# A change to a kernel

A Trainium2 kernel in raw Bass. Each change is traced through the code before it is run; then its result is given, and at the end why.

## The inputs

The reference program's inputs, by name, type and shape:

~~~text
L0_attn_x: float32 [4, 1024, 512]
L0_attn_Wq: float32 [512, 512]
L0_attn_Wk: float32 [512, 512]
L0_attn_Wv: float32 [512, 512]
L0_attn_Wo: float32 [512, 512]
L0_attn_rms_w: float32 [512]
L0_ffn_W_syn: float32 [2048, 512]
L0_ffn_b_syn: float32 [2048]
L0_ffn_W_out: float32 [512, 2048]
L0_ffn_b_out: float32 [512]
L0_ffn_gamma: float32 [512]
L0_ffn_beta: float32 [512]
~~~

## The kernel

This version passes the check below. Parts that the changes do not touch are left out, as marked.

~~~python
from contextlib import ExitStack
import concourse.bass as bass
from concourse import mybir
F32 = mybir.dt.float32
F16 = mybir.dt.float16
BF16 = mybir.dt.bfloat16
I32 = mybir.dt.int32
ALU = mybir.AluOpType
ACT = mybir.ActivationFunctionType
AX = mybir.AxisListType
P = 128
E = 512
H, DH = 16, 32
HG = H // 4
N = 2048
KB = E // P
NB = N // P
TOPK = max(1, int(N * (1.0 - 0.9)))
NT = 32
CHUNKS = 8
RING = 5
XS = 256.0
# ... lines 23 to 25 left out
LN_EPS = 1e-5
RANKS = 32
AIM = 19.5
# ... lines 29 to 34 left out
def build(nc, x, Wq, Wk, Wv, Wo, rms_w, W_syn, b_syn, W_out, b_out, gamma, beta,
          t_rot, t_dmask, t_qdec, t_kdec, t_rc, t_keep, t_ident, t_iota, out):
    ctx = ExitStack()
    with ctx:
        def sb(name, shape, dt):
            return ctx.enter_context(nc.sbuf_tensor(name, shape, dt))[:]
# ... lines 41 to 52 left out
        rc = sb("rc", [P, CHUNKS, HG], F32)
# ... lines 54 to 81 left out
        hl = sb("hl", [P, 2, N], F16)
        xrn = sb("xrn", [P, RING, 2, E], F32)
        xr, xn = xrn[:, :, 0, :], xrn[:, :, 1, :]
# ... lines 85 to 87 left out
        aT = pair_a[:, 0:E].rearrange("p (g c) -> p g c", g=HG)
        sq = pair_a[:, E:2 * E].rearrange("p (g c) -> p g c", g=HG)
        weighed = [Pr[:, 0], Pr[:, 1], aT, sq]
        state = sb("state", [P, P], F32)
# ... lines 92 to 97 stand in the diff
        st6 = sb("st6", [P, 2, 6], F32)
        seed6 = sb("seed6", [P, 4, 6], F32)
        c = sb("c", [P, 64], F32)
        names = {}
        def col(name, n=1):
            k = names.setdefault(name, sum(m for m in widths.values()))
            widths.setdefault(name, n)
            return c[:, k:k + n]
        widths = {}
        mv, ve, r256, nm = col("mv", 2), col("ve"), col("r256"), col("nm")
        mvD, veD, rD = col("mvD", 2), col("veD"), col("rD")
# ... lines 109 to 117 stand in the diff
        tops = col("tops", 5)
        step_up, mant, att_factor, wo_back = col("step_up"), col("mant"), col("att_factor"), col("wo_back")
        failed = fail.bitcast(BF16)[:, 0:1]
        failint = sb("failint", [P, 1], I32)
        pc = sb("pc", [P, 64], F32)
        rmsw = sb("rmsw", [P, KB], F32)
        syn_thr, out_thr = (pc[:, 21:22], pc[:, 22:23]), (pc[:, 46:47], pc[:, 47:48])
        bs16 = cand[:, 1, 0:N // P]
# ... lines 126 to 140 left out
        p_ffn, p_wo = pb("p_ffn"), pb("p_wo")
# ... lines 142 to 148 left out
        S = {k: sem(k) for k in (
            *(f"{w}_loaded{q}" for w in ("syn", "out") for q in range(4)), *(f"qkv_loaded{m}" for m in range(3)),
            "synT0", "synT2", "syn_flip", "syn_flat1", "syn_flat3", "x_flip", *(f"outT{q}" for q in range(4)),
            "ident_loaded", "ident16_ready", "rot_loaded", "b_loaded", "bb_loaded", "rows_loaded", "tables_loaded", "dmask_loaded", "wo_loaded", "constants",
            "qkv_abs", "row_ready", "row_top", "row_all", "qkv_scale", "qkv_whi0", "qkv_whi1", "qkv_whi2", "qkv_wlo",
            "bsyn_max", "bout_ready", "syn_abs", "syn_absv", "syn_sum", "syn_thr", "syn_sign", "syn_tern",
# ... lines 155 to 169 left out
        def wait(eng, name, tile, per, n):
            value = tile.n * per + n
            if value <= 0:
                return
            eng.wait_ge(S[name], value)
        def apart(eng):
            eng.sem_inc(S["passed"], 1)
        def slot(ring, t):
            return ring[:, t.n % RING, :]
# ... lines 179 to 181 left out
        def net(d):
            return slot(xn, d) if d.n >= NT - 3 else y
# ... lines 184 to 187 left out
        T28, T29, T30, T31 = Tile(NT // 2 - 2, 0), Tile(NT // 2 - 2, 1), Tile(NT // 2 - 1, 0), Tile(NT // 2 - 1, 1)
# ... lines 189 to 312 left out
        def _(act):
            def sums(w, parts):
                for q in parts:
# ... lines 316 to 321 left out
                    nc.scalar.activation(signs_b, (out_in if w == "out" else syn_in)[q], ACT.Abs,
                                         accum_out=pc[:, n:n + 1]).then_inc(S[f"{w}_abs"], 1)
# ... lines 324 to 326 left out
            def qkv_sums(m):
# ... lines 328 to 330 left out
                nc.scalar.activation(signs_b, qkv_in[:, m].rearrange("p b d -> p (b d)"), ACT.Abs,
                                     accum_out=pc[:, 24 + m:25 + m]).then_inc(S["qkv_abs"], 1)
            def qkv_high(m):
                act.wait_ge(S["qkv_scale"], m + 1)
                nc.scalar.activation(wqkv[:, 0, :, m * E:(m + 1) * E], qkv_in[:, m], ACT.Copy,
                                     scale=pc[:, 36 + m:37 + m]).then_inc(S[f"qkv_whi{m}"], 1)
            def wo_rows():
                act.wait_ge(S["wo_scaled"], KB)
                act.wait_ge(S["syn_flip"], 4)
                nc.scalar.activation(signs_b, wo_in.rearrange("p b n -> p (b n)"), ACT.Abs,
                                     accum_out=pc[:, 57:58]).then_inc(S["wo_abs"], 1)
# ... lines 342 to 346 left out
            def attention_high(u):
# ... lines 348 to 351 left out
                nc.scalar.activation(ahl[:, 0], aT, ACT.Copy).then_inc(S["ah_ready"], 1)
# ... lines 353 to 358 left out
            def out_mean():
                act.wait_ge(S["out_sum"], 1)
                nc.scalar.activation(pc[:, 8:12], rowsums["out"], ACT.Copy, scale=1.0 / (N * E),
                                     accum_out=scale_out).then_inc(S["out_mean"], 1)
            def qkv_out(b, m):
                wait(act, "qkv_done", b, 3, m + 1)
                if m == 0:
                    wait(act, "kv_done", b, 1, -1)
                    wait(act, "vd_ready", b, 1, -1)
# ... lines 368 to 373 stand in the diff
                if a.n == 4:
                    act.wait_ge(S["outT1"], 16)
                nc.scalar.activation(slot(xn, a), slot(xr, a), ACT.Identity, scale=r256,
                                     bias=nm).then_inc(S["xn_ready"], 1)
# ... lines 378 to 380 left out
                nc.scalar.activation(xhl[:, 0, :], slot(xr, a), ACT.Identity, scale=r256,
                                     bias=nm).then_inc(S["xh_ready"], 1)
            def qk_high(b):
                for m in range(2):
                    wait(act, "rot_step", b, 4, 4)
                    wait(act, "kST" if m else "qST", b, 16, 0)
                    nc.scalar.activation(qks[:, m, 0], qk[:, b.par, m * E:(m + 1) * E], ACT.Copy).then_inc(S["qk_hi"], 1)
            def syn_flat(q):
                for g in range(4):
                    act.wait_ge(S["syn_flip"], 2 * q - 2 + g + 1)
                    nc.scalar.activation(wsynT[:, 4 * q + g].rearrange("p k t -> p (k t)"), flips[q][g],
                                         ACT.Copy).then_inc(S["syn_flat3"], 1)
# ... lines 393 to 428 left out
            def first_count(t):
                wait(act, "guess_ready", t, 1, 1)
                wait(act, "z_out", t, 4, 4)
                wait(act, "av_done", t, 1, 0)
                nc.scalar.activation(unused, z[:, t.par, :], ACT.Sign, bias=nt0, accum_out=s1).then_inc(S["sum1"], 1)
            def second_count(t):
                wait(act, "nt_step", t, 5, 2)
                nc.scalar.activation(unused, z[:, t.par, :], ACT.Sign, bias=nt1, accum_out=s2).then_inc(S["sum2"], 1)
            def third_count(t):
                wait(act, "nt_step", t, 5, 5)
# ... lines 439 to 442 left out
                nc.scalar.activation(dst, z[:, t.par, :], ACT.Sign, bias=nt2, scale=BELOW,
                                     accum_out=s3).then_inc(S["sum3"], 1)
            def hidden_high(u, src):
# ... lines 446 to 449 left out
                nc.scalar.activation(hl[:, 0, :], src, ACT.Copy).then_inc(S["hi_ready"], 1)
            def out_normalised(d):
                wait(act, "yst", d, 4, 4)
                nc.scalar.activation(net(d), net(d), ACT.Identity, scale=rD, bias=mrD).then_inc(S["yn_ready"], 1)
            def attention_out(t):
                wait(act, "av_done", t, 1, 1)
                wait(act, "al_ready", t, 1, 0)
                nc.scalar.activation(aT, heads_out, ACT.Copy).then_inc(S["aT_ready"], 1)
                wait(act, "ss_done", t, 1, 0)
# ... lines 459 to 469 stand in the diff
                wait(act, "xT_ready", Tile(1, 0), 16, 16)
                sign("out", out_in[3][:, N // 2:N], halves_3[1], out_thr[1])
                sign("out", out_in[3], out_t[3], out_thr[0])
                attention_out(t)
                qk_high(Tile(0, 1))
                act.wait_ge(S["out_tern2"], 1)
                sign("out", out_in[0], signs_b, out_thr[1])
                act.wait_ge(S["outT2"], 16)
# ... lines 478 to 492 stand in the diff
                sign("out", out_in[1], out_t[1], out_thr[0])
                normalised(a)
                attention_out(t)
                qk_high(b)
            def step(act, i, p):
                a, b, t, u, d = (stage(i, p, k) for k in (2, 1, 0, -1, -2))
                if t.n == 0:
                    first_step()
                    return
# ... lines 502 to 524 stand in the diff
                wait(act, "ffn_done", T31, 1, 0)
# ... lines 526 to 545 stand in the diff
            last_steps()
        @block.gpsimd
        def _(pool):
            nc.gpsimd.memset(mhalf, -0.5).then_inc(S["constants"], 1)
            nc.gpsimd.memset(half, 0.5).then_inc(S["constants"], 1)
# ... lines 551 to 557 stand in the diff
                wait(pool, "xn_ready", a, 1, 1)
                wait(pool, "xh_ready", a, 1, 1)
                nc.gpsimd.tensor_tensor(xhl[:, 1, :], slot(xn, a), xhl[:, 0, :], ALU.subtract).then_inc(S["xl_ready"], 1)
            def biases(a):
                wait(pool, "xl_ready", a, 1, 1)
                nc.gpsimd.tensor_tensor(slot(xn, a), slot(xn, a), boutx, ALU.add).then_inc(S["xnb_ready"], 1)
                nc.gpsimd.tensor_tensor(slot(xr, a), slot(xr, a), bet, ALU.add).then_inc(S["beta_added"], 1)
            def rotary(b):
                wait(pool, "qkv_out", b, 3, 2)
                trig = rot[:, b.n % CHUNKS]
                q4 = qk[:, b.par, :].rearrange("p (h a e) -> p h a e", a=2, e=16)
# ... lines 569 to 576 left out
            def rotary_added(b):
# ... lines 578 to 580 left out
                nc.gpsimd.tensor_tensor(q4[:, :, :, 0:8], q4[:, :, :, 0:8], r4, ALU.add).then_inc(S["rot_step"], 1)
            def qk_low(b):
                for m in range(2):
                    wait(pool, "qk_hi", b, 2, m + 1)
                    nc.gpsimd.tensor_tensor(qks[:, m, 1], qk[:, b.par, m * E:(m + 1) * E], qks[:, m, 0],
                                            ALU.subtract).then_inc(S["qk_lo"], 1)
            def q_joined(t):
                wait(pool, "qST", t, 16, 16)
                wait(pool, "inter_done", t, 1, -1)
                nc.gpsimd.tensor_tensor(qTd, qkT[:, 0, 0], qkT[:, 0, 1], ALU.add).then_inc(S["qT_joined"], 1)
# ... lines 591 to 597 stand in the diff
                pool.wait_ge(S["rot_loaded"], 16)
# ... lines 599 to 610 left out
                nc.gpsimd.tensor_tensor(pc[:, 55:56], pc[:, 52:53], half, ALU.pow).then_inc(S["spread_root"], 1)
# ... lines 612 to 614 left out
            def hidden_low(u, src):
                wait(pool, "hi_ready", u, 1, 1)
                wait(pool, "loT", u, 16, 0)
                nc.gpsimd.tensor_tensor(hl[:, 1, :], src, hl[:, 0, :], ALU.subtract).then_inc(S["lo_ready"], 1)
            def attention_low(u):
                wait(pool, "ah_ready", u, 1, 1)
                wait(pool, "w_out", u, 1, 2 if u.n < NT - 1 else 1)
                nc.gpsimd.tensor_tensor(ahl[:, 1], aT, ahl[:, 0], ALU.subtract).then_inc(S["al_ready"], 1)
            def out_root(d):
                wait(pool, "yst", d, 4, 3)
                nc.gpsimd.tensor_tensor(rD, veD, mhalf, ALU.pow).then_inc(S["rD_ready"], 1)
            def squares_added(t):
                wait(pool, "sq_ready", t, 1, 1)
                nc.gpsimd.tensor_tensor(sq[:, 0:2, :], sq[:, 0:2, :], sq[:, 2:4, :], ALU.add).then_inc(S["sq_sum"], 1)
                wait(pool, "sq_sum", t, 2, 1)
                nc.gpsimd.tensor_tensor(sq[:, 0, :], sq[:, 0, :], sq[:, 1, :], ALU.add).then_inc(S["sq_sum"], 1)
            def out_scaled(d):
                wait(pool, "yn_ready", d, 1, 1)
                nc.gpsimd.tensor_tensor(net(d), net(d), gam, ALU.mult).then_inc(S["yg_ready"], 1)
            def out_added(d):
                wait(pool, "yg_ready", d, 1, 1)
                wait(pool, "att_added", d, 1, 1)
                if d.n < NT - 3:
                    wait(pool, "out_stored", d, 16, 0)
                nc.gpsimd.tensor_tensor(final(d), net(d), slot(xr, d), ALU.add).then_inc(S["out_ready"], 1)
            def out_threshold():
                pool.wait_ge(S["out_mean"], 1)
                nc.gpsimd.tensor_scalar(out_thr[0], scale_out, 1e-8, 0.5, ALU.add, ALU.mult).then_inc(S["out_thr"], 1)
                pool.wait_ge(S["out_thr"], 1)
                nc.gpsimd.tensor_scalar(out_thr[1], out_thr[0], -1.0, 1.0, ALU.mult, ALU.mult).then_inc(S["out_thr"], 1)
            def step(pool, i, p):
# ... lines 646 to 648 left out
                wait(pool, "qkv_out", t, 3, 3)
                wait(pool, "kv_done", t, 1, 0)
                if t.n == 0:
                    pool.wait_ge(S["tables_loaded"], 5 * 16)
# ... lines 653 to 669 stand in the diff
                if u:
                    hidden_low(u, z[:, u.par, :])
# ... lines 672 to 677 stand in the diff
                    rotary_added(b)
                    wait(pool, "fail_ready", t, 1, 1)
                if a:
                    low_half(a)
                if d:
                    out_root(d)
                if t.n == 0:
# ... lines 685 to 687 left out
                    nc.gpsimd.tensor_scalar(boutx, boutx, XS, 1.0, ALU.mult, ALU.mult).then_inc(S["bout_ready"], 1)
                    pool.wait_ge(S["bout_ready"], 1)
# ... lines 690 to 696 stand in the diff
                    squares_added(t)
                    if b.n < NT - 1:
                        rotary_added(b)
                if d and b.n < NT - 1:
# ... lines 701 to 703 left out
            def last_steps():
                root_of_squares(T30)
                wait(pool, "h_ready", T30, 1, 1)
                out_scaled(T28)
                out_added(T28)
                q_joined(T31)
                attention_low(T30)
                hidden_low(T30, z[:, 0, :])
                squares_added(T31)
                root_of_squares(T31)
                pool.wait_ge(S["hq_ready"], 1)
                attention_low(T31)
                out_root(T29)
                out_scaled(T29)
                out_added(T29)
                out_root(T30)
                out_scaled(T30)
                out_added(T30)
                out_root(T31)
# ... lines 723 to 726 left out
        def _(pe):
            after = {(1, 0): ("qkv_out", 2), (1, 1): ("qkv_out", 3), (0, 3): ("qkv_out", 6), (0, 4): ("qkv_out", 5),
                     (1, 3): ("z_out", 4), (1, 4): ("z_out", 3)}
            def row_flipped(k):
# ... lines 731 to 736 left out
                nc.tensor.transpose(p_ffn[0:1, at:at + P], pc[:, c0:c0 + 1], ident).then_inc(S["row_ready"], 1)
# ... lines 738 to 768 left out
            def projection(b, n, between=None):
# ... lines 770 to 793 left out
                bank = proj[(b.par + (n if n < 3 else 3 + turn(b, n - 3))) % 2]
                for m, (k, w) in enumerate(pairs):
# ... lines 796 to 799 left out
                    last = nc.tensor.matmul(bank, xT[:, b.par, k, :], w, start=m == 0, stop=m == len(pairs) - 1)
                last.then_inc(S["qkv_done" if n < 3 else "z_done"], 1)
# ... lines 802 to 808 stand in the diff
                row_spread(0)
# ... lines 810 to 1020 left out
        def _(dve):
            done = [0]
            def then(ins):
                done[0] += 1
                ins.then_inc(S["seed"], 1)
                dve.wait_ge(S["seed"], done[0])
# ... lines 1027 to 1037 left out
            def qkv_factor(m):
                dve.wait_ge(S["row_all"], m + 1)
                bound, pow_, scale = pc[:, 27 + m:28 + m], pc[:, 33 + m:34 + m], pc[:, 36 + m:37 + m]
# ... lines 1041 to 1079 left out
            def biases():
                dve.wait_ge(S["b_loaded"], 16)
                then(nc.vector.tensor_reduce(pc[:, 40:41], bs16, AX.X, ALU.max))
                then(nc.vector.tensor_reduce(pc[:, 42:43], bs16, AX.X, ALU.min))
                then(nc.vector.tensor_scalar(pc[:, 42:43], pc[:, 42:43], -1.0, None, ALU.mult))
                nc.vector.tensor_tensor(pc[:, 40:41], pc[:, 40:41], pc[:, 42:43], ALU.max).then_inc(S["bsyn_max"], 1)
# ... lines 1086 to 1092 left out
            def syn_weights():
# ... lines 1094 to 1098 left out
                then(nc.vector.tensor_scalar(pc[:, 42:43], pc[:, 42:43], 1e-30, None, ALU.max))
                pow2(pc[:, 43:44], pc[:, 42:43])
                then(nc.vector.reciprocal(pc[:, 44:45], pc[:, 43:44]))
                nc.vector.tensor_scalar(pc[:, 44:45], pc[:, 44:45], 16384.0, None, ALU.mult).then_inc(S["gb_scale"], 1)
                dve.wait_ge(S["gb_scale"], 1)
                then(nc.vector.scalar_tensor_tensor(gs, scale_syn, 0.5 / XS, pc[:, 44:45], ALU.mult, ALU.mult))
# ... lines 1105 to 1107 left out
                    nc.vector.tensor_copy(wsynT[:, 4 + g].rearrange("p k t -> p (k t)"),
                                          flips[1][g]).then_inc(S["syn_flat1"], 1)
# ... lines 1110 to 1119 stand in the diff
            def z_chunk(b, n):
                wait(dve, "z_done", b, 4, turn(b, n) + 1)
                if n == 0:
                    wait(dve, "lo_ready", b, 1, -1)
                nc.vector.scalar_tensor_tensor(z[:, b.par, n * 512:(n + 1) * 512], proj[(b.par + 3 + turn(b, n)) % 2], gs,
                                               gb[:, n * 512:(n + 1) * 512], ALU.mult, ALU.add).then_inc(S["z_out"], 1)
# ... lines 1126 to 1128 left out
            def prologue():
# ... lines 1130 to 1143 left out
                dve.wait_ge(S["tables_loaded"], 5 * 16)
                dve.wait_ge(S["gb_ready"], 1)
                for n in (0, 1, 3, 2):
                    z_chunk(first, n)
                    wait(dve, "z_out", first, 4, turn(first, n) + 1)
                    then(nc.vector.bn_stats(seed6[:, n, :], z[:, 0, n * 512:(n + 1) * 512]))
                    if n == 3:
                        row_topped(4)
                then(nc.vector.bn_aggr(pc[:, 50:52], seed6))
# ... lines 1153 to 1159 stand in the diff
                wo_factor()
            def wo_high():
                dve.wait_ge(S["wo_factor"], 1)
                nc.vector.tensor_scalar(wo[:, 0], wo_in, pc[:, 58:59], None, ALU.mult).then_inc(S["wo_high"], 1)
            def wo_low():
                dve.wait_ge(S["wo_high"], 1)
                dve.wait_ge(S["wo_factor"], 1)
                nc.vector.scalar_tensor_tensor(wo[:, 1], wo_in, pc[:, 58:59], wo[:, 0], ALU.mult,
                                               ALU.subtract).then_inc(S["wo_low"], 1)
            def ternary_of_signs(q, n):
                dve.wait_ge(S["out_sign"], n)
                if q < 3:
                    nc.vector.tensor_tensor(out_t[q], out_t[q], signs_b, ALU.add).then_inc(S[f"out_tern{q}"], 1)
                else:
                    for l in range(2):
                        part = out_t[q][:, l * N // 2:(l + 1) * N // 2]
                        nc.vector.tensor_tensor(part, part, halves_3[l], ALU.add).then_inc(S["out_tern3"], 1)
# ... lines 1177 to 1200 left out
            def attention_normalised(u):
                wait(dve, "factors_spread", u, 1, 1)
                wait(dve, "aT_ready", u, 1, 1)
                spread = p_wo[:, P:2 * P].unsqueeze(1).to_broadcast([P, HG, P])
                nc.vector.scalar_tensor_tensor(aT, spread, AS, aT, ALU.mult, ALU.mult).then_inc(S["an_ready"], 1)
            def segments(t, k):
                wait(dve, "w_out", t, 1, 1)
                wait(dve, "top_step", t, 12, 0)
                for n in range(4 * k, 4 * k + 4):
                    nc.vector.max(cand[:, 0, 8 * n:8 * n + 8], masked[:, n * SEG:(n + 1) * SEG]).then_inc(S["seg_done"], 1)
            def flags(u, counted):
                wait(dve, "fail_all", u, 1, 1)
# ... lines 1213 to 1219 stand in the diff
                wait(dve, "ss_done", u, 1, 1)
                nc.vector.tensor_scalar(veR, sbank[0][:, 0:1], 1.0 / E, LN_EPS, ALU.mult, ALU.add).then_inc(S["veR_ready"], 1)
            def threshold(u):
                wait(dve, "fail_count", u, 1, 1)
                missed = dve.value_load(failint[0:1, 0:1])
                with dve.If(missed > 0):
                    wait(dve, "seg_done", u, 16, 16)
                    nc.vector.tensor_copy(masked, z[:, u.par, :]).then_inc(S["general"], 1)
                    with dve.Fori(0, TOPK // 8) as r:
# ... lines 1229 to 1238 left out
                    nc.vector.tensor_copy(val, fb8[:, TOPK % 8 - 1:TOPK % 8]).then_inc(S["general"], 1)
# ... lines 1240 to 1242 left out
                nc.vector.tensor_scalar(thr, val, 0.0, None, ALU.max).then_inc(S["thr_ready"], 1)
            def next_guess(u):
                nc.vector.tensor_scalar(vq, val, -0.25, None, ALU.mult).then_inc(S["guess_step"], 1)
                wait(dve, "guess_step", u, 1, 1)
                nc.vector.scalar_tensor_tensor(nt0, nt0, 0.75, vq, ALU.mult, ALU.add).then_inc(S["guess_ready"], 1)
            def hidden(u, dst):
# ... lines 1249 to 1266 stand in the diff
                if d.n < NT - 3:
# ... lines 1268 to 1287 stand in the diff
                wait(dve, "sum3", t, 1, 1)
                nc.vector.tensor_scalar(rank, s3, -0.5, TOPK - N / 2, ALU.mult, ALU.add).then_inc(S["top_step"], 1)
                wait(dve, "seg_done", t, 16, 16)
                nc.vector.tensor_reduce(m8, cand[:, 0, :].rearrange("p (s k) -> p s k", k=8)[:, :, 7], AX.X,
                                        ALU.max).then_inc(S["top_step"], 1)
                for r in range(RANKS // 8):
                    if r == 2 and between:
                        between()
                    nc.vector.max(top[:, 8 * r:8 * r + 8], cand[:, r % 2, :]).then_inc(S["top_step"], 1)
                    if r < RANKS // 8 - 1:
                        wait(dve, "top_step", t, 12, 3 + 2 * r)
                        nc.vector.match_replace(cand[:, (r + 1) % 2, :], top[:, 8 * r:8 * r + 8], cand[:, r % 2, :],
                                                -BIG).then_inc(S["top_step"], 1)
                        wait(dve, "top_step", t, 12, 4 + 2 * r)
                wait(dve, "top_step", t, 12, 9)
# ... lines 1303 to 1324 stand in the diff
                dve.wait_ge(S["dmask_loaded"], 16)
                probs(t, 0)
                probs(t, 1)
                z_chunk(b, 0)
# ... lines 1329 to 1332 left out
                z_chunk(b, 1)
                segments(t, 3)
                ternary_of_signs(3, 5)
                selection(t)
# ... lines 1337 to 1349 stand in the diff
                segments(t, 2)
# ... lines 1351 to 1354 left out
                z_chunk(b, 0)
                probs(t, 2)
                dve.wait_ge(S["out_mean"], 1)
                then(nc.vector.scalar_tensor_tensor(so, scale_out, 0.5 * XS / 16384.0, pc[:, 43:44], ALU.mult,
# ... lines 1359 to 1365 left out
            def step(dve, i, p):
# ... lines 1367 to 1370 left out
                z_chunk(t, 3)
# ... lines 1372 to 1377 left out
                hidden(u, z[:, u.par, :])
# ... lines 1379 to 1408 stand in the diff
                segments(t, 3)
                selection(t)
                z_chunk(b, 2)
# ... lines 1412 to 1415 left out
            def last_low(q):
                dve.wait_ge(S["hq_high"], q + 1)
                nc.vector.tensor_tensor(hT[:, NB + 4 * q:NB + 4 * q + 4, :].rearrange("p b t -> p (b t)"), h_flips[q],
                                        hT[:, 4 * q:4 * q + 4, :].rearrange("p b t -> p (b t)"),
                                        ALU.subtract).then_inc(S["hq_low"], 1)
            def last_steps():
                z_chunk(T31, 3)
                flags(T30, p_wo[0:1, 0:1])
                state_moved(T30)
                mean_square(T30)
                threshold(T30)
# ... lines 1427 to 1437 stand in the diff
                probs(T31, 1)
# ... lines 1439 to 1442 left out
                attention_added(T30)
                segments(T31, 2)
# ... lines 1445 to 1467 stand in the diff
                wait(dve, "xnb_ready", T31, 1, 1)
                for l in range(2):
                    part = last[:, l * E // 2:(l + 1) * E // 2]
                    wait(dve, "ffn_done", T31, 1, l + 1)
                    nc.vector.scalar_tensor_tensor(part, half_ffn[l], so, part, ALU.mult, ALU.add).then_inc(S["y_ready"], 1)
                    wait(dve, "y_ready", T31, 1, l + 1)
                    nc.vector.bn_stats(st6[:, l, :], part).then_inc(S["half_stat"], 1)
                dve.wait_ge(S["half_stat"], 2)
                nc.vector.bn_aggr(mvD, st6).then_inc(S["yst"], 2)
                wait(dve, "yst", T31, 4, 2)
                nc.vector.tensor_scalar(veD, mvD[:, 1:2], LN_EPS * XS * XS, None, ALU.add).then_inc(S["yst"], 1)
                wait(dve, "yst", T31, 4, 3)
                nc.vector.scalar_tensor_tensor(last, last, mvD[:, 0:1], gam, ALU.subtract, ALU.mult).then_inc(S["t_ready"], 1)
                dve.wait_ge(S["t_ready"], 1)
                wait(dve, "rD_ready", T31, 1, 1)
                wait(dve, "att_added", T31, 1, 1)
                nc.vector.scalar_tensor_tensor(last, last, rD, slot(xr, T31), ALU.mult, ALU.add).then_inc(S["out_ready"], 1)
# ... lines 1485 to 1489 left out
def tables():
# ... lines 1491 to 1506 left out
    rc = keep[:, :, None] * np.repeat(rg.T ** 128.0, DH, axis=0)[:, None, :]
# ... lines 1508 to 1533 left out
~~~

## The check

Each version is built for the chip and then run in the instruction-level simulator with its race detector on. The run must end, and the outputs must be finite and agree with the reference within bounds. A version can fail by a data race, a semaphore race, a deadlock, NaN or inf, wrong values, a read of memory that it has not written, or a refusal by the build. The simulator fills memory that was never written with NaN and refuses most reads of bytes that still belong to an earlier tile.

## Change 1, to the kernel above

~~~diff
--- before.py
+++ after.py
@@ -92,6 +92,7 @@
         kvs = sb("kvs", [P, P], F32)
         pair_b = sb("pair_b", [P, 2 * E], F32)
         y, o = pair_b[:, 0:E], pair_b[:, E:2 * E]
+        dump_x, dump_y = sb("dump_x", [P, E], BF16), sb("dump_y", [P, E], BF16)
         cand = sb("cand", [P, 2, SEGS * 8], F32)
         top = sb("top", [P, RANKS], F32)
         sel = sb("sel", [P, RANKS], F32)
@@ -109,9 +110,12 @@
         mrD = col("mrD")
         veR, rstdR = col("veR"), col("rstdR")
         mhalf, half = col("mhalf"), col("half")
+        xsum, xmean, xvar, eps_x = (col(k) for k in ("xsum", "xmean", "xvar", "eps_x"))
+        ysum, ymean, yvar, eps_y = (col(k) for k in ("ysum", "ymean", "yvar", "eps_y"))
+        none_left, crowded = col("none_left"), col("crowded")
         nt0, nt1, pre, nt2, t2 = (col(k) for k in ("nt0", "nt1", "pre", "nt2", "t2"))
         s1, s2, s3, rank, val, m8, fail, thr = (col(k) for k in ("s1", "s2", "s3", "rank", "val", "m8", "fail", "thr"))
-        ndh, off, vq = col("ndh"), col("off"), col("vq")
+        ndh, noff, vq = col("ndh"), col("noff"), col("vq")
         gs, so, ppp = col("gs"), col("so"), col("ppp")
         scale_syn, scale_out = col("scale_syn"), col("scale_out")
         fb8 = col("fb8", 8)
@@ -368,6 +372,52 @@
                 dst = qk[:, b.par, m * E:(m + 1) * E] if m < 2 else v[:, b.par, :]
                 nc.scalar.activation(dst, proj[(b.par + m) % 2], ACT.Copy,
                                      scale=QS / (WS * XS)).then_inc(S["qkv_out"], 1)
+            def row_stats(a):
+                act.wait_ge(S[f"x_loaded{a.par}"], a.half * 16 + 16)
+                nc.scalar.activation(dump_x, slot(xr, a), ACT.Copy, accum_out=xsum).then_inc(S["ln_stat"], 1)
+                wait(act, "ln_stat", a, 4, 1)
+                nc.scalar.activation(xmean, xsum, ACT.Copy, scale=-1.0 / E).then_inc(S["ln_stat"], 1)
+                wait(act, "ln_stat", a, 4, 2)
+                nc.scalar.activation(dump_x, slot(xr, a), ACT.Square, bias=xmean, accum_out=xvar).then_inc(S["ln_stat"], 1)
+                wait(act, "ln_stat", a, 4, 3)
+                nc.scalar.activation(ve, xvar, ACT.Identity, scale=1.0 / (E * XS * XS), bias=eps_x).then_inc(S["ln_stat"], 1)
+            def row_shift(a):
+                wait(act, "r256_ready", a, 1, 1)
+                nc.scalar.activation(nm, xmean, ACT.Copy, scale=r256).then_inc(S["nm_ready"], 1)
+            def out_stats(d):
+                wait(act, "y_ready", d, 1, 1)
+                nc.scalar.activation(ymean, ysum, ACT.Copy, scale=-1.0 / E).then_inc(S["yst"], 1)
+                wait(act, "yst", d, 4, 1)
+                nc.scalar.activation(dump_y, net(d), ACT.Square, bias=ymean, accum_out=yvar).then_inc(S["yst"], 1)
+                wait(act, "yst", d, 4, 2)
+                nc.scalar.activation(veD, yvar, ACT.Identity, scale=1.0 / E, bias=eps_y).then_inc(S["yst"], 1)
+            def out_shift(d):
+                wait(act, "rD_ready", d, 1, 1)
+                nc.scalar.activation(mrD, ymean, ACT.Copy, scale=rD).then_inc(S["yst"], 1)
+            def state_scaled(t):
+                wait(act, "state_ready", t, 1, 0)
+                if t.n == 0:
+                    act.wait_ge(S["constants"], 7)
+                    act.wait_ge(S["tables_loaded"], 5 * 16)
+                for g in range(HG):
+                    head = slice(g * DH, (g + 1) * DH)
+                    nc.scalar.activation(kvs[:, head], state[:, head], ACT.Copy,
+                                         scale=rc[:, t.n % CHUNKS, g:g + 1]).then_inc(S["kvs_ready"], 1)
+            def search_begun(t):
+                wait(act, "guess_ready", t, 1, 1)
+                nc.scalar.activation(pre, nt0, ACT.Identity, bias=noff).then_inc(S["nt_step"], 1)
+            def guess_moved(t):
+                wait(act, "sum1", t, 1, 1)
+                wait(act, "nt_step", t, 5, 1)
+                nc.scalar.activation(nt1, s1, ACT.Identity, scale=ndh, bias=pre).then_inc(S["nt_step"], 1)
+            def guess_settled(t):
+                wait(act, "nt_step", t, 5, 2)
+                nc.scalar.activation(pre, nt1, ACT.Identity, bias=noff).then_inc(S["nt_step"], 1)
+                wait(act, "sum2", t, 1, 1)
+                wait(act, "nt_step", t, 5, 3)
+                nc.scalar.activation(nt2, s2, ACT.Identity, scale=ndh, bias=pre).then_inc(S["nt_step"], 1)
+                wait(act, "nt_step", t, 5, 4)
+                nc.scalar.activation(t2, nt2, ACT.Copy, scale=-1.0).then_inc(S["nt_step"], 1)
             def normalised(a):
                 wait(act, "nm_ready", a, 1, 1)
                 wait(act, "y_ready", a, 1, -RING + 1)
@@ -459,11 +509,15 @@
                 nc.scalar.activation(sq, heads_out, ACT.Square).then_inc(S["sq_ready"], 1)
             def first_step():
                 t = Tile(0, 0)
+                search_begun(t)
                 first_count(t)
+                guess_moved(t)
                 second_count(t)
+                guess_settled(t)
                 out_mean()
                 normalised(Tile(1, 0))
                 third_count(t)
+                state_scaled(t)
                 sign("out", out_in[2], signs_b, out_thr[1])
                 sign("out", out_in[2], out_t[2], out_thr[0])
                 sign("out", out_in[3][:, 0:N // 2], halves_3[0], out_thr[1])
@@ -478,15 +532,19 @@
                 sign("out", out_in[0], out_t[0], out_thr[0])
             def second_step():
                 a, b, t, u = Tile(1, 1), Tile(1, 0), Tile(0, 1), Tile(0, 0)
+                search_begun(t)
+                first_count(t)
+                guess_moved(t)
                 diagonal(u)
-                first_count(t)
                 second_count(t)
+                guess_settled(t)
                 qkv_out(b, 0)
                 hidden_high(u, z[:, u.par, :])
                 attention_high(u)
                 qkv_out(b, 1)
                 third_count(t)
                 qkv_out(b, 2)
+                state_scaled(t)
                 act.wait_ge(S["out_tern0"], 1)
                 sign("out", out_in[1], signs_b, out_thr[1])
                 act.wait_ge(S["outT0"], 16)
@@ -502,23 +560,28 @@
                 if t.n == 1:
                     second_step()
                     return
+                search_begun(t)
+                first_count(t)
+                guess_moved(t)
                 diagonal(u)
-                first_count(t)
+                second_count(t)
+                guess_settled(t)
+                qkv_out(b, 0)
                 hidden_high(u, z[:, u.par, :])
-                if t.n == 2:
-                    second_count(t)
-                qkv_out(b, 0)
-                if t.n > 2:
-                    second_count(t)
+                qkv_out(b, 1)
                 attention_high(u)
-                qkv_out(b, 1)
                 third_count(t)
+                qkv_out(b, 2)
+                state_scaled(t)
                 if a:
+                    row_stats(a)
+                out_stats(d)
+                if a:
+                    row_shift(a)
                     normalised(a)
-                qkv_out(b, 2)
-                if d:
-                    out_normalised(d)
                 attention_out(t)
+                out_shift(d)
+                out_normalised(d)
                 qk_high(b)
             def last_high(q):
                 act.wait_ge(S["hq_flip"], q + 1)
@@ -526,20 +589,27 @@
                 nc.scalar.activation(hT[:, 4 * q:4 * q + 4, :].rearrange("p b t -> p (b t)"), h_flips[q],
                                      ACT.Copy).then_inc(S["hq_high"], 1)
             def last_steps():
+                search_begun(T31)
+                first_count(T31)
+                guess_moved(T31)
                 diagonal(T30)
-                first_count(T31)
                 second_count(T31)
+                guess_settled(T31)
                 attention_high(T30)
                 hidden_high(T30, z[:, 0, :])
                 third_count(T31)
+                out_stats(T29)
                 attention_out(T31)
+                out_shift(T29)
                 diagonal(T31)
                 attention_high(T31)
                 last_high(0)
                 last_high(1)
                 out_normalised(T29)
+                out_stats(T30)
                 last_high(2)
                 last_high(3)
+                out_shift(T30)
                 out_normalised(T30)
             prologue()
             run_steps(act, step)
@@ -551,7 +621,9 @@
             nc.gpsimd.memset(ones, 1.0).then_inc(S["constants"], 1)
             nc.gpsimd.memset(ones16, 1.0).then_inc(S["constants"], 1)
             nc.gpsimd.memset(state, 0.0).then_inc(S["constants"], 1)
-            pool.wait_ge(S["constants"], 5)
+            nc.gpsimd.memset(eps_x, LN_EPS / (XS * XS)).then_inc(S["constants"], 1)
+            nc.gpsimd.memset(eps_y, LN_EPS * XS * XS).then_inc(S["constants"], 1)
+            pool.wait_ge(S["constants"], 7)
             def power(dst, src, name):
                 nc.gpsimd.tensor_tensor(dst, src, mhalf, ALU.pow).then_inc(S[name], 1)
             def low_half(a):
@@ -591,7 +663,7 @@
             def prologue():
                 first, second = Tile(0, 0), Tile(0, 1)
                 for a in (first, second):
-                    wait(pool, "ln_stat", a, 3, 3)
+                    wait(pool, "ln_stat", a, 4, 4)
                     power(r256, ve, "r256_ready")
                     low_half(a)
                 pool.wait_ge(S["qkv_wlo"], 3)
@@ -653,17 +725,13 @@
                 nc.gpsimd.tensor_tensor(vd.rearrange("p (h e) -> p h e", h=H),
                                         v[:, t.par, :].rearrange("p (h e) -> p h e", h=H),
                                         kdec.unsqueeze(2).to_broadcast([P, H, DH]), ALU.mult).then_inc(S["vd_ready"], 1)
-                wait(pool, "state_ready", t, 1, 0)
-                k = rc[:, t.n % CHUNKS, :]
-                nc.gpsimd.tensor_tensor(kvs.rearrange("p (g e) -> p g e", g=HG), state.rearrange("p (g e) -> p g e", g=HG),
-                                        k.unsqueeze(2).to_broadcast([P, HG, DH]), ALU.mult).then_inc(S["kvs_ready"], 1)
                 if t.n == 1:
                     wait(pool, "h_ready", u, 1, 1)
                     biases(t)
                 if t.n > 0:
                     q_joined(t)
-                if a:
-                    wait(pool, "ln_stat", a, 3, 3)
+                if a and t.n < 2:
+                    wait(pool, "ln_stat", a, 4, 4)
                     power(r256, ve, "r256_ready")
                 if t.n == 0:
                     out_threshold()
@@ -672,6 +740,11 @@
                     attention_low(u)
                 if t.n == 2:
                     biases(t)
+                if a and t.n > 1:
+                    wait(pool, "ln_stat", a, 4, 4)
+                    power(r256, ve, "r256_ready")
+                if t.n > 1:
+                    biases(b)
                 if t.n == 1:
                     rotary(b)
                     squares_added(t)
@@ -690,7 +763,6 @@
                     biases(t)
                     squares_added(t)
                 if t.n > 1:
-                    biases(b)
                     rotary(b)
                     if b.n == NT - 1:
                         rotary_added(b)
@@ -802,7 +874,7 @@
             def prologue():
                 first, second = Tile(0, 0), Tile(0, 1)
                 pe.wait_ge(S["ident_loaded"], 16)
-                pe.wait_ge(S["constants"], 5)
+                pe.wait_ge(S["constants"], 7)
                 pe.wait_ge(S["ident16_ready"], 1)
                 x_flipped(first)
                 row_flipped(0)
@@ -1110,10 +1182,10 @@
             def row_stats(a):
                 dve.wait_ge(S[f"x_loaded{a.par}"], a.half * 16 + 16)
                 nc.vector.bn_stats(st6[:, 0, :], slot(xr, a)).then_inc(S["ln_stat"], 1)
-                wait(dve, "ln_stat", a, 3, 1)
+                wait(dve, "ln_stat", a, 4, 1)
                 nc.vector.bn_aggr(mv, st6[:, 0:1, :]).then_inc(S["ln_stat"], 1)
-                wait(dve, "ln_stat", a, 3, 2)
-                nc.vector.tensor_scalar(ve, mv[:, 1:2], LN_EPS, 1.0 / (XS * XS), ALU.add, ALU.mult).then_inc(S["ln_stat"], 1)
+                wait(dve, "ln_stat", a, 4, 2)
+                nc.vector.tensor_scalar(ve, mv[:, 1:2], LN_EPS, 1.0 / (XS * XS), ALU.add, ALU.mult).then_inc(S["ln_stat"], 2)
             def row_shift(a):
                 wait(dve, "r256_ready", a, 1, 1)
                 nc.vector.tensor_scalar(nm, mv[:, 0:1], r256, -1.0, ALU.mult, ALU.mult).then_inc(S["nm_ready"], 1)
@@ -1153,7 +1225,7 @@
                 nc.vector.tensor_scalar(pc[:, 52:53], pc[:, 51:52], 1e-30, None, ALU.max).then_inc(S["spread"], 1)
                 dve.wait_ge(S["spread_root"], 1)
                 then(nc.vector.tensor_scalar(ndh, pc[:, 55:56], -0.5 / 359.4, None, ALU.mult))
-                then(nc.vector.tensor_scalar(off, pc[:, 55:56], 0.5 / 359.4 * (N - 2 * (TOPK - AIM)), None, ALU.mult))
+                then(nc.vector.tensor_scalar(noff, pc[:, 55:56], -0.5 / 359.4 * (N - 2 * (TOPK - AIM)), None, ALU.mult))
                 then(nc.vector.tensor_scalar(pc[:, 56:57], pc[:, 50:51], -1.0, None, ALU.mult))
                 nc.vector.scalar_tensor_tensor(nt0, pc[:, 55:56], -1.2816, pc[:, 56:57], ALU.mult,
                                                ALU.add).then_inc(S["guess_ready"], 1)
@@ -1213,7 +1285,7 @@
                 nc.vector.tensor_copy(failint[0:1, 0:1], counted).then_inc(S["fail_count"], 1)
             def state_moved(u):
                 wait(dve, "kv_done", u, 1, 1)
-                wait(dve, "kvs_ready", u, 1, 1)
+                wait(dve, "kvs_ready", u, 4, 4)
                 kp = keep[:, u.n % CHUNKS:u.n % CHUNKS + 1]
                 nc.vector.scalar_tensor_tensor(state, sbank[2][:, 0:P], kp, kvs, ALU.mult, ALU.add).then_inc(S["state_ready"], 1)
             def mean_square(u):
@@ -1249,18 +1321,6 @@
                 wait(dve, "thr_ready", u, 1, 1)
                 nc.vector.scalar_tensor_tensor(dst, z[:, u.par, :], thr, z[:, u.par, :], ALU.is_ge,
                                                ALU.mult).then_inc(S["h_ready"], 1)
-            def first_step(t):
-                wait(dve, "sum1", t, 1, 1)
-                wait(dve, "nt_step", t, 5, 1)
-                nc.vector.tensor_scalar(nt1, s1, ndh, pre, ALU.mult, ALU.add).then_inc(S["nt_step"], 1)
-            def second_step(t):
-                wait(dve, "nt_step", t, 5, 2)
-                nc.vector.tensor_scalar(pre, nt1, off, None, ALU.subtract).then_inc(S["nt_step"], 1)
-                wait(dve, "sum2", t, 1, 1)
-                wait(dve, "nt_step", t, 5, 3)
-                nc.vector.tensor_scalar(nt2, s2, ndh, pre, ALU.mult, ALU.add).then_inc(S["nt_step"], 1)
-                wait(dve, "nt_step", t, 5, 4)
-                nc.vector.tensor_scalar(t2, nt2, -1.0, None, ALU.mult).then_inc(S["nt_step"], 1)
             def network_out(d):
                 wait(dve, "ffn_done", d, 1, 1)
                 wait(dve, "xnb_ready", d, 1, 1)
@@ -1268,20 +1328,13 @@
                     wait(dve, "out_ready", d, 1, 0)
                 if d.n == 0:
                     dve.wait_ge(S["out_tern1"], 1)
-                nc.vector.scalar_tensor_tensor(net(d), p_ffn, so, slot(xn, d), ALU.mult, ALU.add).then_inc(S["y_ready"], 1)
-            def out_stats(d):
-                wait(dve, "y_ready", d, 1, 1)
-                nc.vector.bn_stats(st6[:, 1, :], net(d)).then_inc(S["yst"], 1)
-            def out_moments(d):
-                wait(dve, "yst", d, 4, 1)
-                nc.vector.bn_aggr(mvD, st6[:, 1:2, :]).then_inc(S["yst"], 1)
-                wait(dve, "yst", d, 4, 2)
-                nc.vector.tensor_scalar(veD, mvD[:, 1:2], LN_EPS * XS * XS, None, ALU.add).then_inc(S["yst"], 1)
-            def out_shift(d):
-                wait(dve, "rD_ready", d, 1, 1)
-                nc.vector.tensor_scalar(mrD, mvD[:, 0:1], rD, -1.0, ALU.mult, ALU.mult).then_inc(S["yst"], 1)
+                wait(dve, "yst", d, 4, 0)
+                nc.vector.scalar_tensor_tensor(net(d), p_ffn, so, slot(xn, d), ALU.mult, ALU.add,
+                                               accum_out=ysum).then_inc(S["y_ready"], 1)
             def below(t):
                 wait(dve, "nt_step", t, 5, 5)
+                if t.n == 0:
+                    dve.wait_ge(S["wo_low"], 1)
                 nc.vector.scalar_tensor_tensor(masked, z[:, t.par, :], t2, z[:, t.par, :], ALU.is_le,
                                                ALU.mult).then_inc(S["w_out"], 1)
             def selection(t, between=None):
@@ -1303,22 +1356,16 @@
                 nc.vector.scalar_tensor_tensor(sel, iota, rank, top, ALU.is_equal, ALU.mult,
                                                accum_out=val).then_inc(S["top_step"], 1)
                 wait(dve, "top_step", t, 12, 10)
-                nc.vector.tensor_scalar(pre, val, 0.0, None, ALU.is_le).then_inc(S["top_step"], 1)
-                nc.vector.tensor_scalar(s1, m8, val, None, ALU.is_gt).then_inc(S["top_step"], 1)
+                nc.vector.tensor_scalar(none_left, val, 0.0, None, ALU.is_le).then_inc(S["top_step"], 1)
+                nc.vector.tensor_scalar(crowded, m8, val, None, ALU.is_gt).then_inc(S["top_step"], 1)
                 wait(dve, "top_step", t, 12, 12)
-                nc.vector.tensor_scalar(failed, pre, s1, None, ALU.max).then_inc(S["fail_ready"], 1)
-            def search_begun(t):
-                wait(dve, "guess_ready", t, 1, 1)
-                nc.vector.tensor_scalar(pre, nt0, off, None, ALU.subtract).then_inc(S["nt_step"], 1)
+                nc.vector.tensor_scalar(failed, none_left, crowded, None, ALU.max).then_inc(S["fail_ready"], 1)
             def initial_step():
                 t, b, a = Tile(0, 0), Tile(0, 1), Tile(1, 0)
                 row_stats(a)
-                search_begun(t)
                 wo_high()
-                first_step(t)
                 row_shift(a)
                 wo_low()
-                second_step(t)
                 below(t)
                 segments(t, 0)
                 segments(t, 1)
@@ -1337,13 +1384,10 @@
                 z_chunk(b, 2)
             def following_step():
                 t, b, a, u = Tile(0, 1), Tile(1, 0), Tile(1, 1), Tile(0, 0)
-                search_begun(t)
-                first_step(t)
                 row_stats(a)
                 attention_normalised(u)
                 ternary_of_signs(0, 7)
                 row_shift(a)
-                second_step(t)
                 below(t)
                 segments(t, 0)
                 segments(t, 1)
@@ -1379,30 +1423,17 @@
                 if t.n == 1:
                     following_step()
                     return
-                if a:
-                    row_stats(a)
-                search_begun(t)
-                first_step(t)
-                if a:
-                    row_shift(a)
-                if d:
-                    network_out(d)
-                    out_stats(d)
+                network_out(d)
                 attention_normalised(u)
-                if d:
-                    out_moments(d)
-                second_step(t)
                 below(t)
                 segments(t, 0)
                 segments(t, 1)
                 q_decayed(t)
                 probs(t, 0)
                 probs(t, 1)
-                z_chunk(b, 0)
                 probs(t, 2)
                 probs(t, 3)
-                if d:
-                    out_shift(d)
+                z_chunk(b, 0)
                 segments(t, 2)
                 z_chunk(b, 1)
                 attention_added(u)
@@ -1427,11 +1458,8 @@
                 next_guess(T30)
                 factors(T30)
                 hidden(T30, z[:, 0, :])
-                search_begun(T31)
-                first_step(T31)
                 network_out(T29)
                 attention_normalised(T30)
-                second_step(T31)
                 below(T31)
                 q_decayed(T31)
                 probs(T31, 0)
@@ -1445,23 +1473,17 @@
                 segments(T31, 3)
                 selection(T31, lambda: mean_square(T31))
                 factors(T31)
-                out_stats(T29)
                 attention_normalised(T31)
                 flags(T31, sbank[0][0:1, 1:2])
                 threshold(T31)
                 last_hidden(0)
-                out_moments(T29)
                 network_out(T30)
                 last_hidden(1)
-                out_shift(T29)
                 last_low(0)
                 last_hidden(2)
                 last_low(1)
                 last_hidden(3)
-                out_stats(T30)
-                out_moments(T30)
                 last_low(2)
-                out_shift(T30)
                 last_low(3)
                 attention_added(T31)
                 last = net(T31)
~~~

### Trace

1. Hunks in order.
- `dump_x`, `dump_y`: two new [P,512] BF16 SBUF buffers.
- `c`: ten new columns; `off` becomes `noff`.
- ACT gains `row_stats`, `row_shift`, `out_stats`, `out_shift`, `state_scaled` and the search helpers. Semaphores: `ln_stat`, `nm_ready`, `yst`, `kvs_ready`, `nt_step`.
- ACT `first_step`, `second_step`, `step`, `last_steps`: new order.
- Pool: two more memsets, `constants` 5 to 7, `ln_stat` 3 to 4 per tile, kvs multiply removed, `biases(b)` earlier.
- PE: `constants` 7.
- DVE: `row_stats` adds 4, `noff` is negated, `kvs_ready` is 4 per tile, the search and out statistics are removed, `network_out` gains `ysum` and a `yst` wait, and `selection` gets its own scratch columns.
- DVE `last_steps`: T29 and T30 statistics removed; the T31 tail is untouched.

2. Columns. mv..nm 5, mvD..rD 4, mrD 1, veR/rstdR 2, mhalf/half 2, new 10, nt group 5, s group 8, ndh/noff/vq 3, gs/so/ppp 3, scales 2, fb8 8, tops 5, last four 4: 62 of 64. The dumps add 2 KiB per partition; the total cannot be formed.

3. `eps_x`, `eps_y`. Could ACT read them before they are set? Pool memsets them. ACT's `state_scaled` at t=0 does `act.wait_ge(S["constants"], 7)`, ahead of every ACT `row_stats` and `out_stats`, which start at t=2. That closes.

4. `ln_stat` has two writers. DVE handles tiles 0..3 at 1+1+2=4, total 16. ACT's first tile is n=4 and waits for 17. ACT got there through `normalised` of tile 3, which waits on `nm_ready`. That comes from DVE `row_shift` after `r256_ready`, which Pool gives after `ln_stat` 16. So all DVE increments precede ACT's. The arithmetic agrees: Square with bias -mean, then 1/(E·XS²) and LN_EPS/XS². `nm` = xmean·r256 is negative, as before.

5. Does ACT overwrite `r256`, `nm` or `ve` while the preceding tile uses them? Pool's `low_half` waits for `xn_ready` and `xh_ready` before its next `power`, and ACT's `row_shift` waits for `r256_ready`. `ve` is rewritten only after that wait. Closed.

6. Search. `pre = nt0 + noff` equals the old nt0 - off, and `nt1 = s1*ndh + pre` is the same. `pre` is rewritten after `nt_step` 2, which covers its read. For t=1, DVE's `next_guess(u)` rewrites `nt0` after `sum3` of tile 0, itself after all five `nt_step` counts. `t2`, read by `below`, is rewritten only after `guess_ready` of the next tile. That follows `selection`, whose segments waited on `w_out`. `none_left` and `crowded` keep DVE off ACT's `pre` and `s1`. Safe.

7. kvs. ACT makes four increments per tile and `state_moved` waits `u,4,4`: 4 for tile 0, 64 for tile 15, 124 for tile 30. `state_scaled(t)` waits `state_ready`, so the old kvs has been read. T31 needs none. `rc` is covered by `tables_loaded` 80. Group slices of 32 match the old broadcast.

8. Is there a wait cycle at t≥2? ACT's `out_stats(d)` needs DVE `network_out(d)`, which now stands before `below(t)`, with `yst` 4d from the previous step's `out_shift`. Pool's `ln_stat` wait follows `attention_low(u)`, which needs `below(t)`, which needs `nt_step` 5, already issued on ACT. DVE now takes `z_chunk(b, 0)` after four `probs`; whether PE waits on `z_out` before scores 2 and 3 lies in left-out lines. No cycle appears in print.

9. `yst` in a middle tile, d=10: ACT takes it 41, 42, 43; Pool's `out_root` waits 43; `out_shift` makes 44; `out_normalised` waits 44; DVE's `network_out` of tile 11 waits 44 before writing `ysum`. One writer so far, each reuse ordered.

10. `yst` at the end. ACT's tail is `out_stats(T30)`, `last_high(2)`, `last_high(3)`, `out_shift(T30)`, `out_normalised(T30)`. Counts are 121, 122, 123, then `out_shift` gives 124. The unchanged DVE tail for T31 has `nc.vector.bn_aggr(mvD, st6).then_inc(S["yst"], 2)`. Previously DVE raised every `yst`, so T30's four came first on that queue. Now ACT raises T30's. Does anything hold DVE's +2 until `out_shift(T30)` is done?

11. What precedes `bn_aggr`: DVE's `network_out(T30)` waits `yst` 120 only. `last_low(3)` waits `hq_high` 4, from ACT's `last_high(3)`, which stands before `out_shift(T30)`. Then come `attention_added(T31)` (body left out), `xnb_ready` T31, `ffn_done` T31 and `half_stat` 2. The printed waits name work that does not use `mrD` of T30; none waits on `yst` 124 or `yn_ready` T30. `out_shift(T30)` itself waits `rD_ready` from Pool, where `out_root(T30)` stands behind `out_scaled(T29)` and `out_added(T29)`. The engines synchronise only through semaphores, as the Trainium skill's architecture overview ("The Big Picture") states.

12. Consequence in numbers: with `yst` at 123 and `out_shift(T30)` pending or in flight, DVE's +2 gives 125. ACT's `wait(act, "yst", d, 4, 4)` in `out_normalised(T30)` asks 124 and can be met by DVE's increment instead of the `mrD` write. The read of `mrD` would then be unprotected. DVE's own wait for 126 needs all 124 of ACT's plus 2, so it is sound, and so is the later `veD` write. The +2 is unordered with ACT's wait on every schedule, whichever arrives first.

13. Other end accesses: `mvD` is DVE-only now, and `rD` for T30 and T31 is ordered through `yn_ready` on Pool. These close.

14. Weighing: all transfers to ACT close by named waits except the shared `yst` at the T30/T31 border. There two engines increment one semaphore without order against a wait for 124. The forecast is a semaphore race on `yst`; a left-out wait inside `attention_added` or PE's T31 work is the only thing that could order it.

Verdict before the run: it fails with a semaphore race (chance of passing: 14 in 100).

### Result

The version deadlocked.

~~~text
DeadlockException: Deadlock detected!
simulate(): machine quiescent with 41 timeline(s) still parked — deadlock:
  core 0 I-12507: parked on SemWait { wait: SyncWait { sync_type: semaphore, id: 195, ant_name: Some("diag_ready"), wait_mode: sem_ge_imm, wait_value: Some(32), wait_reg: None }, receive_overhead_ns: 29 }
  core 0 I-12
~~~

## Trying a fix

The cut message shows one waiter on `diag_ready` at 32, likely PE waiting for `diagonal(T31)`; the other parked entries are missing. ACT runs `out_shift(T29)` before `diagonal(T31)` and `attention_high(T31)`. It needs `rD_ready` 30, but Pool's `out_root(T29)` follows `attention_low(T31)`, which waits for `ah_ready` 32 from that `attention_high(T31)`. This is a cycle, set off by the added `out_shift(T29)`. With Pool's order kept, the shift must follow `attention_high(T31)`, yet precede `last_high(0)` and `last_high(1)`: DVE's `network_out(T30)` needs `yst` 120 before `last_hidden(1)`, which likely feeds `hq_flip` 2. Beside it stands the fault of steps 10 to 12: DVE's +2 on `yst` is unordered with ACT's wait for 124, so here DVE is made to wait for 124 first.

~~~diff
--- before.py
+++ after.py
@@ -601,7 +601,7 @@
                 out_stats(T29)
                 attention_out(T31)
-                out_shift(T29)
                 diagonal(T31)
                 attention_high(T31)
+                out_shift(T29)
                 last_high(0)
                 last_high(1)
@@ -1496,4 +1496,5 @@
                     nc.vector.bn_stats(st6[:, l, :], part).then_inc(S["half_stat"], 1)
                 dve.wait_ge(S["half_stat"], 2)
+                wait(dve, "yst", T31, 4, 0)
                 nc.vector.bn_aggr(mvD, st6).then_inc(S["yst"], 2)
                 wait(dve, "yst", T31, 4, 2)
~~~

ACT now gives `ah_ready` 32 before it asks for `rD_ready` 30, and `yst` 120 arrives before `last_high(0)`. DVE's +2 follows all 124 increments of ACT, so it cannot race with the wait for 124. The new DVE wait needs `out_root(T30)` and `last_high(3)`, and no printed line makes either depend on T31's `bn_aggr`. Left-out PE waits, or races that the deadlock hid, remain the risk; passing is more likely than not. Chance of passing: 72 in 100.

The patched version passed the check.

The run confirms that the two edits together remove the deadlock and leave no race the detector reports; the patched version was not run on a chip. Neither was tested alone, so the `yst` wait is not proven needed. The patch cures the fault and gives up the overlap of T31's `bn_aggr` with `out_shift(T30)`. That the shift must "precede `last_high(0)`" is false: `last_hidden(0)` stands ahead of `network_out(T30)`. The `diag_ready` and `hq_flip` readings guess at left-out lines.

## Why change 1 failed

The rule comes from the Trainium skill: its page "PSUM — Partial Sum Buffer" states that the ScalarE, VectorE and GpSimdE queues are strict FIFO, so an unmet wait holds everything behind it.

Before the change DVE issued `out_shift(T29)`, so its wait on `rD_ready` did not stand ahead of `attention_high(T31)` on ACT. A chip would hang too, by the same waits and FIFO order (not run).

The trace in hindsight. No step visited ACT's `last_steps` against Pool's for a cycle. Step 8 asked about a wait cycle only "at t≥2", in the steady step. Step 11 listed Pool's `out_root(T30)` "behind `out_scaled(T29)` and `out_added(T29)`" but did not look two lines higher, where `attention_low(T31)` stands ahead of `out_root(T29)`. It was assumed that ACT gets to `out_stats(T30)` at all.

The counts of steps 2, 4, 7, 9 and 12 hold. Step 12's shared `yst` is a sound suspicion by the printed waits, but ACT is held at `out_shift(T29)`, so this version never reaches that point and the run did not show it. The patched version has DVE wait for 124 before its +2, which orders that increment after those that ACT's wait counted. Step 14 is wrong that all transfers to ACT close except the shared `yst`: the move of `out_shift(T29)` does not. Its deadlock is certain on every schedule, so the forecast of a semaphore race is wrong too.

To carry over. When an instruction that waits on another engine moves to a new queue, run the prologue and tail of both queues side by side as well as the steady step. Check that the awaited producer does not stand behind something that the moved instruction now holds up.
